# Layer-0 attention softmax: moving the probability copies to ScalarE and taking the exponential of every third head after its transpose

A Trainium2 kernel in raw Bass, reviewed for correctness before it was run.

## The reference

~~~python
import numpy as np
import jax
import jax.numpy as jnp
def _softmax(x, axis=-1):
    return jax.nn.softmax(x, axis=axis)
def _gelu(x):
    return jax.nn.gelu(x, approximate=True)
def _silu(x):
    return jax.nn.silu(x)
def _sigmoid(x):
    return jax.nn.sigmoid(x)
def _layernorm(x, axis=-1, eps=1e-05):
    m = jnp.mean(x, axis=axis, keepdims=True)
    v = jnp.var(x, axis=axis, keepdims=True)
    return (x - m) / jnp.sqrt(v + eps)
def _scatter_add(tgt, idx, src, axis=0):
    return tgt.at[idx].add(src)
def _segment_sum(src, seg, n):
    return jax.ops.segment_sum(src, seg, n)
kernel_name = 'mk_recurrent_d2_jaxref_r8_f7e1cc'
def setup_inputs(seed: int=0):
    np.random.seed(seed)
    _w = jnp.asarray
    def _L0_attn_setup():
        import jax, jax.numpy as jnp
        import numpy as np
        D_MODEL = 256
        N_HEADS = 16
        HEAD_DIM = D_MODEL // N_HEADS
        BATCH = 2
        SEQ = 256
        def apply_rope(x):
            b, h, t, d = x.shape
            half = d // 2
            pos = jnp.arange(t, dtype=x.dtype)[:, None]
            inv_freq = 1.0 / 10000.0 ** (jnp.arange(half, dtype=x.dtype) / half)
            angles = pos * inv_freq[None, :]
            sin = jnp.sin(angles)[None, None]
            cos = jnp.cos(angles)[None, None]
            x1, x2 = (x[..., :half], x[..., half:])
            return jnp.concatenate([x1 * cos - x2 * sin, x1 * sin + x2 * cos], axis=-1)
        key = jax.random.key(seed)
        ks = jax.random.split(key, 5)
        scale = 1.0 / np.sqrt(D_MODEL)
        x = jax.random.normal(ks[0], (BATCH, SEQ, D_MODEL), dtype=jnp.float32)
        Wq = jax.random.normal(ks[1], (D_MODEL, D_MODEL), dtype=jnp.float32) * scale
        Wk = jax.random.normal(ks[2], (D_MODEL, D_MODEL), dtype=jnp.float32) * scale
        Wv = jax.random.normal(ks[3], (D_MODEL, D_MODEL), dtype=jnp.float32) * scale
        Wo = jax.random.normal(ks[4], (D_MODEL, D_MODEL), dtype=jnp.float32) * scale
        return {'x': x, 'Wq': Wq, 'Wk': Wk, 'Wv': Wv, 'Wo': Wo}
    _L0_attn_in = _L0_attn_setup()
    def _L0_ffn_setup():
        import jax, jax.numpy as jnp
        import numpy as np
        ALPHA = 1.702
        LIMIT = 7.0
        TOP_K = 4
        B, S, H = (1, 128, 256)
        E, D = (16, 256)
        key = jax.random.key(seed)
        ks = jax.random.split(key, 7)
        s = 0.02
        return {'hidden_states': jax.random.normal(ks[0], (B, S, H), dtype=jnp.float32), 'router_weight': jax.random.normal(ks[1], (E, H), dtype=jnp.float32) * s, 'router_bias': jax.random.normal(ks[2], (E,), dtype=jnp.float32) * s, 'gate_up_proj': jax.random.normal(ks[3], (E, H, 2 * D), dtype=jnp.float32) * s, 'gate_up_proj_bias': jax.random.normal(ks[4], (E, 2 * D), dtype=jnp.float32) * s, 'down_proj': jax.random.normal(ks[5], (E, D, H), dtype=jnp.float32) * s, 'down_proj_bias': jax.random.normal(ks[6], (E, H), dtype=jnp.float32) * s}
    _L0_ffn_in = _L0_ffn_setup()
    def _L1_attn_setup():
        import jax, jax.numpy as jnp
        import numpy as np
        B, N, E = (4, 512, 256)
        H_DIM = 256
        HEADS = 16
        DH = H_DIM // HEADS
        LN_EPS = 1e-05
        def _heads(t):
            b, n, _ = t.shape
            return t.reshape(b, n, HEADS, DH).transpose(0, 2, 1, 3)
        def _layernorm(x, g, b):
            mu = jnp.mean(x, axis=-1, keepdims=True)
            var = jnp.mean(jnp.square(x - mu), axis=-1, keepdims=True)
            return (x - mu) * jax.lax.rsqrt(var + LN_EPS) * g + b
        key = jax.random.key(seed)
        ks = jax.random.split(key, 10)
        s = 1.0 / np.sqrt(E)
        so = 1.0 / np.sqrt(H_DIM)
        return {'x': jax.random.normal(ks[0], (B, N, E), jnp.float32), 'Wqk': jax.random.normal(ks[1], (E, H_DIM), jnp.float32) * s, 'bqk': jnp.zeros((H_DIM,), jnp.float32), 'Wv': jax.random.normal(ks[2], (E, H_DIM), jnp.float32) * s, 'bv': jnp.zeros((H_DIM,), jnp.float32), 'Wu': jax.random.normal(ks[3], (E, H_DIM), jnp.float32) * s, 'bu': jnp.zeros((H_DIM,), jnp.float32), 'Wo': jax.random.normal(ks[4], (H_DIM, E), jnp.float32) * so, 'bo': jnp.zeros((E,), jnp.float32), 'ln_g': jnp.ones((H_DIM,), jnp.float32), 'ln_b': jnp.zeros((H_DIM,), jnp.float32)}
    _L1_attn_in = _L1_attn_setup()
    def _L1_ffn_setup():
        import jax, jax.numpy as jnp
        import numpy as np
        B, S, H = (1, 128, 256)
        E = 32
        K = 4
        I = 96
        SI = 512
        WSCALE = 0.02
        key = jax.random.key(seed)
        ks = jax.random.split(key, 8)
        inp = {'hidden_states': jax.random.normal(ks[0], (B, S, H), jnp.float32), 'router_w': jax.random.normal(ks[1], (H, E), jnp.float32) * WSCALE, 'w_gate': jax.random.normal(ks[2], (E, H, I), jnp.float32) * WSCALE, 'w_up': jax.random.normal(ks[3], (E, H, I), jnp.float32) * WSCALE, 'w_down': jax.random.normal(ks[4], (E, I, H), jnp.float32) * WSCALE, 'ws_gate': jax.random.normal(ks[5], (H, SI), jnp.float32) * WSCALE, 'ws_up': jax.random.normal(ks[6], (H, SI), jnp.float32) * WSCALE, 'ws_down': jax.random.normal(ks[7], (SI, H), jnp.float32) * WSCALE}
        return inp
    _L1_ffn_in = _L1_ffn_setup()
    _d = {'L0_attn_x': _L0_attn_in['x'], 'L0_attn_Wq': _L0_attn_in['Wq'], 'L0_attn_Wk': _L0_attn_in['Wk'], 'L0_attn_Wv': _L0_attn_in['Wv'], 'L0_attn_Wo': _L0_attn_in['Wo'], 'L0_ffn_router_weight': _L0_ffn_in['router_weight'], 'L0_ffn_router_bias': _L0_ffn_in['router_bias'], 'L0_ffn_gate_up_proj': _L0_ffn_in['gate_up_proj'], 'L0_ffn_gate_up_proj_bias': _L0_ffn_in['gate_up_proj_bias'], 'L0_ffn_down_proj': _L0_ffn_in['down_proj'], 'L0_ffn_down_proj_bias': _L0_ffn_in['down_proj_bias'], 'L1_attn_Wqk': _L1_attn_in['Wqk'], 'L1_attn_bqk': _L1_attn_in['bqk'], 'L1_attn_Wv': _L1_attn_in['Wv'], 'L1_attn_bv': _L1_attn_in['bv'], 'L1_attn_Wu': _L1_attn_in['Wu'], 'L1_attn_bu': _L1_attn_in['bu'], 'L1_attn_Wo': _L1_attn_in['Wo'], 'L1_attn_bo': _L1_attn_in['bo'], 'L1_attn_ln_g': _L1_attn_in['ln_g'], 'L1_attn_ln_b': _L1_attn_in['ln_b'], 'L1_ffn_router_w': _L1_ffn_in['router_w'], 'L1_ffn_w_gate': _L1_ffn_in['w_gate'], 'L1_ffn_w_up': _L1_ffn_in['w_up'], 'L1_ffn_w_down': _L1_ffn_in['w_down'], 'L1_ffn_ws_gate': _L1_ffn_in['ws_gate'], 'L1_ffn_ws_up': _L1_ffn_in['ws_up'], 'L1_ffn_ws_down': _L1_ffn_in['ws_down']}
    _x0 = _d['L0_attn_x']
    _d['L0_attn_x'] = jax.random.normal(jax.random.fold_in(jax.random.key(seed), 1), (4, 256, 256), dtype=_x0.dtype)
    del _x0
    return _d
def reference(L0_attn_x, L0_attn_Wq, L0_attn_Wk, L0_attn_Wv, L0_attn_Wo, L0_ffn_router_weight, L0_ffn_router_bias, L0_ffn_gate_up_proj, L0_ffn_gate_up_proj_bias, L0_ffn_down_proj, L0_ffn_down_proj_bias, L1_attn_Wqk, L1_attn_bqk, L1_attn_Wv, L1_attn_bv, L1_attn_Wu, L1_attn_bu, L1_attn_Wo, L1_attn_bo, L1_attn_ln_g, L1_attn_ln_b, L1_ffn_router_w, L1_ffn_w_gate, L1_ffn_w_up, L1_ffn_w_down, L1_ffn_ws_gate, L1_ffn_ws_up, L1_ffn_ws_down):
    def _L0_attn_ref(x, Wq, Wk, Wv, Wo):
        import jax, jax.numpy as jnp
        import numpy as np
        D_MODEL = 256
        N_HEADS = 16
        HEAD_DIM = D_MODEL // N_HEADS
        BATCH = 2
        SEQ = 256
        def apply_rope(x):
            b, h, t, d = x.shape
            half = d // 2
            pos = jnp.arange(t, dtype=x.dtype)[:, None]
            inv_freq = 1.0 / 10000.0 ** (jnp.arange(half, dtype=x.dtype) / half)
            angles = pos * inv_freq[None, :]
            sin = jnp.sin(angles)[None, None]
            cos = jnp.cos(angles)[None, None]
            x1, x2 = (x[..., :half], x[..., half:])
            return jnp.concatenate([x1 * cos - x2 * sin, x1 * sin + x2 * cos], axis=-1)
        b, t, _ = x.shape
        def proj(W):
            y = jnp.einsum('btd,ed->bte', x, W)
            return y.reshape(b, t, N_HEADS, HEAD_DIM).transpose(0, 2, 1, 3)
        q = apply_rope(proj(Wq))
        k = apply_rope(proj(Wk))
        v = proj(Wv)
        scores = jnp.einsum('bhqd,bhkd->bhqk', q, k) / np.sqrt(HEAD_DIM)
        causal = jnp.tril(jnp.ones((t, t), dtype=bool))
        scores = jnp.where(causal[None, None], scores, -jnp.inf)
        attn = jax.nn.softmax(scores, axis=-1)
        out = jnp.einsum('bhqk,bhkd->bhqd', attn, v)
        out = out.transpose(0, 2, 1, 3).reshape(b, t, D_MODEL)
        return jnp.einsum('btd,ed->bte', out, Wo)
    def _L0_ffn_ref(hidden_states, router_weight, router_bias, gate_up_proj, gate_up_proj_bias, down_proj, down_proj_bias):
        import jax, jax.numpy as jnp
        import numpy as np
        ALPHA = 1.702
        LIMIT = 7.0
        TOP_K = 4
        B, S, H = (1, 128, 256)
        E, D = (16, 256)
        batch, seq, hdim = hidden_states.shape
        x = hidden_states.reshape(-1, hdim)
        T = x.shape[0]
        logits = x @ router_weight.T + router_bias
        top_val, top_idx = jax.lax.top_k(logits, TOP_K)
        top_val = jax.nn.softmax(top_val, axis=-1)
        router_scores = jnp.zeros_like(logits).at[jnp.arange(T)[:, None], top_idx].set(top_val)
        gate_up = jnp.einsum('th,ehd->etd', x, gate_up_proj) + gate_up_proj_bias[:, None, :]
        gate = gate_up[..., ::2]
        up = gate_up[..., 1::2]
        gate = jnp.minimum(gate, LIMIT)
        up = jnp.clip(up, -LIMIT, LIMIT)
        glu = gate * jax.nn.sigmoid(gate * ALPHA)
        out = jnp.einsum('etd,edh->eth', (up + 1.0) * glu, down_proj) + down_proj_bias[:, None, :]
        out = out * router_scores.T[:, :, None]
        out = out.sum(axis=0)
        return out.reshape(batch, seq, hdim)
    def _L1_attn_ref(x, Wqk, bqk, Wv, bv, Wu, bu, Wo, bo, ln_g, ln_b):
        import jax, jax.numpy as jnp
        import numpy as np
        B, N, E = (4, 512, 256)
        H_DIM = 256
        HEADS = 16
        DH = H_DIM // HEADS
        LN_EPS = 1e-05
        def _heads(t):
            b, n, _ = t.shape
            return t.reshape(b, n, HEADS, DH).transpose(0, 2, 1, 3)
        def _layernorm(x, g, b):
            mu = jnp.mean(x, axis=-1, keepdims=True)
            var = jnp.mean(jnp.square(x - mu), axis=-1, keepdims=True)
            return (x - mu) * jax.lax.rsqrt(var + LN_EPS) * g + b
        q = x @ Wqk + bqk
        k = x @ Wqk + bqk
        v = jax.nn.silu(x @ Wv + bv)
        u = jax.nn.silu(x @ Wu + bu)
        q = jax.nn.elu(_heads(q))
        kh = jax.nn.elu(_heads(k))
        vh = _heads(v)
        kv = jnp.einsum('bhnd,bhne->bhde', kh, vh)
        out = jnp.einsum('bhnd,bhde->bhne', q, kv)
        out = out.transpose(0, 2, 1, 3).reshape(x.shape[0], x.shape[1], H_DIM)
        out = _layernorm(out, ln_g, ln_b)
        out = u * out
        return out @ Wo + bo
    def _L1_ffn_ref(hidden_states, router_w, w_gate, w_up, w_down, ws_gate, ws_up, ws_down):
        import jax, jax.numpy as jnp
        import numpy as np
        B, S, H = (1, 128, 256)
        E = 32
        K = 4
        I = 96
        SI = 512
        WSCALE = 0.02
        b, s, h = hidden_states.shape
        x = hidden_states.reshape(-1, h)
        T = x.shape[0]
        shared = jax.nn.silu(x @ ws_gate) * (x @ ws_up) @ ws_down
        logits = x @ router_w
        probs = jax.nn.softmax(logits.astype(jnp.float32), axis=-1)
        topw, topi = jax.lax.top_k(probs, K)
        topw = topw / jnp.sum(topw, axis=-1, keepdims=True)
        topw = topw.astype(hidden_states.dtype)
        combine = jnp.zeros((T, E), hidden_states.dtype).at[jnp.arange(T)[:, None], topi].add(topw)
        g = jnp.einsum('th,ehi->eti', x, w_gate)
        u = jnp.einsum('th,ehi->eti', x, w_up)
        hmid = jax.nn.silu(g) * u
        routed = jnp.einsum('eti,te,eih->th', hmid, combine, w_down)
        return (shared + routed).reshape(b, s, h)
    x = L0_attn_x
    xn = _layernorm(x, axis=-1)
    s = _L0_attn_ref(xn, L0_attn_Wq, L0_attn_Wk, L0_attn_Wv, L0_attn_Wo)
    g = _silu(_L0_ffn_ref(xn, L0_ffn_router_weight, L0_ffn_router_bias, L0_ffn_gate_up_proj, L0_ffn_gate_up_proj_bias, L0_ffn_down_proj, L0_ffn_down_proj_bias))
    x = x + s * g
    xn = _layernorm(x, axis=-1)
    s = _L1_attn_ref(xn, L1_attn_Wqk, L1_attn_bqk, L1_attn_Wv, L1_attn_bv, L1_attn_Wu, L1_attn_bu, L1_attn_Wo, L1_attn_bo, L1_attn_ln_g, L1_attn_ln_b)
    g = _silu(_L1_ffn_ref(xn, L1_ffn_router_w, L1_ffn_w_gate, L1_ffn_w_up, L1_ffn_w_down, L1_ffn_ws_gate, L1_ffn_ws_up, L1_ffn_ws_down))
    x = x + s * g
    return x
_drawn_inputs = setup_inputs
def setup_inputs(seed=0):
    import zlib
    import numpy as np
    out = dict(_drawn_inputs(seed))
    spreads = {'L1_attn_bqk': (0.0, 0.8),
     'L1_attn_bv': (0.0, 0.8),
     'L1_attn_bu': (0.0, 0.8),
     'L1_attn_bo': (0.0, 0.8),
     'L1_attn_ln_g': (1.0, 0.6),
     'L1_attn_ln_b': (0.0, 0.8)}
    factors = {'L0_attn_Wq': 8.0,
     'L0_attn_Wk': 8.0,
     'L0_attn_Wv': 8.0,
     'L0_attn_Wo': 8.0,
     'L0_ffn_router_weight': 8.0,
     'L0_ffn_router_bias': 8.0,
     'L0_ffn_gate_up_proj': 8.0,
     'L0_ffn_gate_up_proj_bias': 8.0,
     'L0_ffn_down_proj': 8.0,
     'L0_ffn_down_proj_bias': 8.0,
     'L1_attn_Wqk': 7.711,
     'L1_attn_Wv': 8.0,
     'L1_attn_Wu': 7.894,
     'L1_attn_Wo': 7.315,
     'L1_ffn_router_w': 8.0,
     'L1_ffn_w_gate': 8.0,
     'L1_ffn_w_up': 8.0,
     'L1_ffn_w_down': 8.0,
     'L1_ffn_ws_gate': 7.484,
     'L1_ffn_ws_up': 7.381,
     'L1_ffn_ws_down': 7.391}
    for name, (base, spread) in spreads.items():
        noise = np.random.default_rng([zlib.crc32(name.encode()), seed]).standard_normal(out[name].shape)
        drawn = base * np.exp(spread * noise) if base else spread * noise
        out[name] = jnp.asarray(drawn.astype(out[name].dtype))
    for name, factor in factors.items():
        out[name] = (out[name] * factor).astype(out[name].dtype)
    return out
~~~

## The kernel before

This version passed the check below.

Parts that the change does not touch are left out, as marked.

~~~python
import concourse.bass as bass
from concourse import mybir
from contextlib import ExitStack
P = 128
D = 256
KD = D // P
TOK = 1024
NTT = TOK // P
TOPK = 4
HEADS, DH = 16, 16
BATCH, SEQ = 4, 256
HALF = 8
MASKED = 1.0e30
E0, F0 = 16, 256
E1, F1 = 32, 96
SH = 512
LIMIT, ALPHA = 7.0, 1.702
EPS = 1e-5
PARTS = 2.0 ** 15
HALF_ROWS = P // 2
def tiles_needed(experts, rows):
    parts = (TOK * TOPK + experts * (rows - 1)) // rows
    return -(-parts * rows // P)
NT0, NT1 = tiles_needed(E0, P), tiles_needed(E1, HALF_ROWS)
C_ID, C_IOTA, C_TOK, C_MASK, C_TRI, C_BD, C_PMOD, C_PART, C_HALF, C_END = (0, 128, 256, 264, 520, 648, 776, 777, 778, 779)
C_COS, C_SIN, C_ALL = C_END, C_END + 2 * SEQ, C_END + 4 * SEQ
# ... lines 27 to 46 left out
def build_program(nc, x, consts, wqkv0, wo0, wr0, rb0, gub0, dnb0, gu0, dn0,
                  wqvu1, b768, wo1, lnrow, bo1, wr1, gu1, dn1, wsgu, wsdn, out):
    f32, bf16, fp16, i32, u32 = mybir.dt.float32, mybir.dt.bfloat16, mybir.dt.float16, mybir.dt.int32, mybir.dt.uint32
    ALU, ACT, AX = mybir.AluOpType, mybir.ActivationFunctionType, mybir.AxisListType
    ctx = ExitStack()
    with ctx:
        def sb(name, shape, dt=f32):
            return ctx.enter_context(nc.sbuf_tensor(name, shape, dt))
        def sem(name):
            return ctx.enter_context(nc.semaphore(name))
        xn_dram = [nc.dram_tensor(f"xn_rows{n}", (TOK, D), f32, kind="Internal").ap() for n in (0, 1)]
        ys_dram = [nc.dram_tensor(f"sorted_rows{n}", (nt * P, D), f32, kind="Internal").ap()
# ... lines 59 to 193 left out
        ps = ctx.enter_context(nc.psum_tensor("ps", [P, 8, 512], f32))
# ... lines 195 to 244 left out
                    self.dn_copied_act = sem("second_down_copied_act")
                    self.hT_done = sem("hidden_turned")
                    self.hT_ready = sem("hT_ready")
                self.sig_ready = sem(f"sigmoid_ready{n}")
                if n == 0:
                    self.h1_ready = sem("half_gated")
                self.h_ready = sem(f"hidden_ready{n}")
                self.y_done = sem(f"down_done{n}")
                self.y_ready = sem(f"weighted_ready{n}")
                self.y_stored = [sem(f"weighted_stored{n}_{j}") for j in range(4)]
                if n == 1:
                    self.f_ready = sem("expert_sum_ready")
                    self.fsig_ready = sem("expert_sum_sigmoid")
                    self.g_done = sem("block_rows_ready")
        L = [Layer(0), Layer(1)]
        (s_rope, s_vst, s_sc, s_mx, s_exp, s_pT, s_pTr, s_pTa, s_pv, s_otr, s_oa, s_rec, s_on,
         s_oT, s_oTr, s_wo, s_s, s_fe, s_sil) = map(sem, (
            "rope_done", "v_columns_ready", "scores_done", "min_ready", "probs_ready", "probsT_done", "probsT_ready", "probsT_ready_act", "half_attended",
            "attn_copied", "attn_turned_back", "recip_ready", "attn_ready", "attnT_done", "attnT_ready",
            "wo_done", "s_read", "half_tanh", "gated"))
        s_four = [sem(f"four_rows_{j}") for j in range(4)]
        s_sum = sem("rows_summed")
        s_heads = [sem(f"heads_placed_{a}") for a in range(2)]
        s_x1 = sem("x1_ready")
        s_x1n = sem("x1_stats")
        s_nmr = sem("shift_ready")
        s_a1h = sem("a1_normalised")
        s_rst = sem("rope_steps")
        s_a1n, s_qe, s_f1, s_gate1 = map(sem, (
            "a1_gated", "q_exp", "routed_sum", "gate1_ready"))
        s_z, s_e, s_row1, s_qT1, s_qT1r, s_kv, s_kvr, s_o1, s_a1, s_a1T, s_a1Tr, s_wo1, s_s1, s_shd, s_shsig, s_shr, s_sdn = map(sem, (
            "z_ready", "rows_gated", "rows1_ready", "q1T_done", "q1T_ready", "kv_done", "kv_ready", "o1_done",
            "a1_ready", "a1T_done", "a1T_ready", "wo1_done", "s1_ready",
# ... lines 278 to 287 left out
        def run_tiles(s, stages):
            def slot4(work):
                return lambda t, j: work(t, t % 4)
            run_steps(s.NT, 4, [(lag, every, slot4(work)) for lag, every, work in stages])
        def run_double_tiles(stages):
            for g in range(NT1 // 4 + max(lag for lag, _ in stages)):
                for lag, work in stages:
                    if 0 <= g - lag < NT1 // 4:
                        work(g - lag)
        def run_pairs(stages):
            run_steps(BATCH * HEADS // 2, BATCH * HEADS // 2, stages)
        def logits_bank(s, p):
            return (2, 3, 4, 4)[p] if s.n else (2, 3, 6, 7)[p]
        def pairs(s, i):
            return wbs[i][:, 0:12 * s.NT].rearrange("p (h n j) -> p h n j", h=2, j=2)
        def narrow_bank(s, i):
            return 5 + i % 2 if s.n else 4 + i % 2
        MIXED = (("up", 0), ("up", 1), ("keys", 0), ("up", 2), ("keys", 1), ("queries", 0), ("up", 3), ("keys", 2),
                 ("queries", 1), ("up", 4), ("keys", 3), ("queries", 2), ("up", 5), ("queries", 3))
        def place_head(eng, half, n):
            q, r, f = n // 8, n // 2 % 4, n % 2
            head = HALF * (4 * q + r)
            eng.dma_start(heads_qk[half][32 * r + HALF * f:32 * r + HALF * (f + 1), :, q, :],
                          qkT[head:head + HALF, half, f, :, :]).then_inc(s_heads[half], 16)
        EARLY_ROWS = ((0, 4), (4, 6), (6, 8))
        ONCE = BATCH * HEADS // 2
        block = ctx.enter_context(nc.Block())
        @block.sync
        def _(sp):
            x_rows = x.rearrange("(t p) d -> p t d", p=P)
            sp.dma_start(xr[:, 0:4, :], x_rows[:, 0:4, :]).then_inc(s_x[0], 16)
            sp.dma_start(cst[:, 0:P], consts[:, 0:P]).then_inc(s_id, 16)
            sp.dma_start(xr[:, 4:8, :], x_rows[:, 4:8, :]).then_inc(s_x[1], 16)
            sp.dma_start(wqkv_sb[:, :, 3 * D:3 * D + E0], wr0).then_inc(s_wr, 16)
            sp.dma_start(cst[:, P:], consts[:, P:C_END]).then_inc(s_cst, 16)
            sp.dma_start(rb0_sb[:, :], rb0.partition_broadcast(P)).then_inc(s_rb, 16)
            sp.dma_start(wqkv_sb[:, :, 0:3 * D], wqkv0).then_inc(s_wqkv, 16)
            sp.wait_ge(s_pool, 1)
            for j in range(3):
                sp.dma_start(bias_f[32 * j:32 * j + E0, 0:2 * F0], gub0).then_inc(s_bias, 16)
# ... lines 328 to 331 left out
            for c in range(4):
                e = slice(c * 4, c * 4 + 4)
                sp.dma_start(dn0_sb.rearrange("p (e n) -> p e n", e=E0)[:, e, :], dn0[:, e, :]).then_inc(s_dn0, 16)
            def store_xn(s):
# ... lines 336 to 358 left out
            def store_tiles(s):
# ... lines 360 to 363 left out
                def place_heads(half, k):
                    if k == 0:
                        sp.wait_ge(s_rope, NTT // 2 * (half + 1))
                    for n in (3 * k, 3 * k + 1):
                        place_head(sp, half, n)
# ... lines 369 to 388 left out
            for n, gate_ups, downs in ((1, (0,), (0,)), (3, (1,), (1,)), (5, (), (2, 3)), (7, (), (4, 5)), (9, (2,), (6,)), (11, (3,), (7,)), (13, (4,), ())):
                sp.wait_ge(s_pv, n)
                for c in gate_ups:
                    gate_up_columns(c)
                for c in downs:
                    down_rows(c)
            sp.wait_ge(s_sc, BATCH * HEADS)
            for c in (5, 6, 7):
                gate_up_columns(c)
            sp.wait_ge(s_sum, BATCH)
            sp.wait_ge(s_pv, 4 * BATCH)
            sp.dma_start(wsgu_sb, wsgu).then_inc(s_tab1, 16)
            sp.dma_start(wsdn_sb, wsdn).then_inc(s_tab1, 16)
# ... lines 402 to 411 left out
        def _(po):
            chain = [0]
            def link(ins):
                chain[0] += 1
                ins.then_inc(s_pool, 1)
                po.wait_ge(s_pool, chain[0])
            def gather_tiles(s):
                ge(po, s.xn_stored, 16 * NTT)
                po.wait_ge(s.lists, 1)
                def gather(t):
                    if s.n == 0:
                        if t >= 4:
                            po.wait_ge(s.xgT_done, t - 3)
                        to, full = xg[:, t % 4, :], s.xg_full[t % 4]
                    else:
                        if t == 4:
                            po.wait_ge(s_wo, BATCH)
                            po.wait_ge(s_mx, 2 * BATCH * HEADS)
                        if t >= 8:
                            po.wait_ge(s.xgT_done, t - 7)
                        to, full = xg1[t % 8], s.xg_full[t // 2 % 4]
                    po.indirect_dma_start(to, None, xn_dram[s.n],
                                          bass.IndirectOffsetOnAxis(ap=gidx[:, t:t + 1], axis=0))\
                      .then_inc(full, 16)
                for t in range(4):
                    gather(t)
                for t in range(4, s.NT):
                    gather(t)
                    if s.n == 0 and t == 7:
                        po.wait_ge(s.lists, 3)
                        po.wait_ge(s.wide_read, NTT)
                        po.wait_ge(s_dn0, 80)
                    if s.n == 0 and t >= 7 and (t - 7) % 3 == 0 and (t - 7) // 3 < NTT:
                        rotate((t - 7) // 3)
                    if s.n == 0 and t in (33, 44):
                        a = t // 44
                        po.wait_ge(s_heads[a], 16 * 32)
                        po.memset(vst[:, 4 * a:4 * a + 4, :, DH:DH + 1], 1.0).then_inc(s_vst, 1)
                        po.memset(vst[:, 4 * a:4 * a + 4, :, DH + 1:], 0.0).then_inc(s_vst, 1)
            def rotate(i):
                at = slice(i % 2 * P, (i % 2 + 1) * P)
                ct, st = (rope_cs[:, c, :, at].unsqueeze(1).broadcast_to([P, 2, 2, P]) for c in range(2))
                raw = qkT[:, i // 4, :, :, i % 4 * P:(i % 4 + 1) * P]
# ... lines 455 to 457 left out
                po.wait_ge(s_rst, 2 * i + 2)
                po.tensor_tensor(raw[:, 0, :, :], raw[:, 0, :, :], rtmp[:, 1, :, :], ALU.subtract)
                po.tensor_tensor(raw[:, 1, :, :], raw[:, 1, :, :], rtmp[:, 0, :, :], ALU.add).then_inc(s_rope, 1)
                po.wait_ge(s_rope, i + 1)
            def gather_four(i):
                ge(po, s_f1, i - 3)
# ... lines 464 to 468 left out
            def gather_back(s):
                po.wait_ge(s.wexp_out, 2 + BATCH)
                for b in range(BATCH):
                    for r in range(2):
# ... lines 473 to 483 left out
            po.wait_ge(s_cst, 16)
            po.tensor_scalar(iota_m[:, :, :], iota.unsqueeze(2).broadcast_to([P, P, 2]), -63.5, None, ALU.add).then_inc(s_tab, 1)
            po.tensor_scalar(iota_t[:, :, :], iota[:, 0:P // 2].unsqueeze(2).broadcast_to([P, P // 2, 2]), float(P), None, ALU.mult).then_inc(s_tab, 1)
            po.wait_ge(s_wqkv, 16)
            for w in range(2):
# ... lines 489 to 502 left out
        def _(ac):
# ... lines 504 to 506 left out
            def turned(s, i):
                ac.wait_ge(s.xT_done, i + 1)
                ac.activation(s.xnT[:, :, i * P:(i + 1) * P],
                              ps[:, i % 2, 0:D].rearrange("p (k t) -> p k t", k=KD), ACT.Copy).then_inc(s.xnT_ready, 1)
            def narrow(s, i):
                ac.wait_ge(s.nar_done, i + 1)
                to = v_rows[:, i, :] if s.n == 0 else u1r[:, i, :]
                ac.activation(to, ps[:, narrow_bank(s, i), 0:D], ACT.Copy).then_inc(s.nar_read, 1)
            def wide(s, i):
                ac.wait_ge(s.wide_done, i + 1)
                if s.n == 0:
                    ac.activation(qkT[:, i // 4, i % 4 // 2, i % 2, :], ps[:, 4 + i % 4, :], ACT.Copy).then_inc(s.wide_read, 1)
                else:
                    ac.activation(rows1[:, 0:2, i, :], ps[:, 4 + i % 4, :].rearrange("p (w n) -> p w n", w=2), ACT.Copy)\
                      .then_inc(s.wide_read, 1)
            def top_exp(s):
                ac.wait_ge(s.lg_read, NTT // 2 + 1)
                ac.activation(wraw[:, :, :], wraw[:, :, :], ACT.Exp).then_inc(s.wexp_out, 1)
            def turn_and_project(s):
                if s.n == 0:
# ... lines 527 to 545 left out
                for upto in columns:
                    for i in upto:
                        ac.wait_ge(s.eq_ready, i + 1)
                        ac.activation(bmat[:, i, :, 0:s.NT, :], eqt[:, i, :, 0:s.NT, :], ACT.Copy, scale=tokid[:, i:i + 1]).then_inc(s.b_ready, 1)
                    if copied == s.n + 1 and s.n == 1:
                        top_exp(s)
# ... lines 552 to 559 left out
            def value_columns(i):
                if i % 4 == 0:
                    ac.wait_ge(s_vst, (2, 8)[i // 4])
                ac.activation(vst[:, i, :, 0:DH], v_rows[:, i, :].rearrange("p (h d) -> p h d", d=DH), ACT.Copy).then_inc(s_vst, 1)
            def tiles(s):
                def turn(t, j):
# ... lines 566 to 586 left out
                def copy_down(p):
                    t = 2 * p + 1
                    if p == 0:
                        ac.wait_ge(s_w1, 256)
                        ac.wait_ge(s.lists, 2)
                        ac.wait_ge(s_wo, BATCH)
                    if p == 1:
                        ac.wait_ge(s.xT_done, NTT)
# ... lines 595 to 598 left out
                    e = ac.snap(second_owner[t % 4], min_val=0, max_val=s.E - 1)
                    ac.activation(dn_second[t % 4], dn1_sb[:, bass.ds(e * D, D)], ACT.Copy).then_inc(s.dn_copied_act, 1)
                def weigh_two(p):
                    for t in (2 * p, 2 * p + 1):
# ... lines 603 to 614 left out
                def place_heads(t, j):
                    if 15 <= t < 26 or 27 <= t < 38:
                        half, k = t // 27, t - (15, 27)[t // 27]
                        if k == 0:
                            ac.wait_ge(s_rope, NTT // 2 * (half + 1))
                        if 3 * k + 2 < 32:
                            place_head(ac, half, 3 * k + 2)
                def bias_rows(t, j):
                    if t == 14:
                        ac.wait_ge(s.rank_done, 4 + NTT)
                        ac.activation(wt_turned, ps[:, 4, :].bitcast(bf16), ACT.Copy).then_inc(s.wexp_out, 1)
                    if t in (17, 19, 21, 23):
                        b = (t - 17) // 2
# ... lines 628 to 652 left out
                    def copy_second(g):
                        copy_down(2 * g + 1)
                    def weigh_first(g):
                        weigh_two(2 * g)
                    def weigh_second(g):
                        weigh_two(2 * g + 1)
                    def silu_rows(g):
                        if g < NTT:
                            row_silu(g, 0)
                    run_double_tiles([(0, turn_four), (1, copy_second), (2, weigh_second), (0, gate_four), (2, silu_rows), (1, weigh_first), (0, copy_first)])
            turn_and_project(L[0])
            tiles(L[0])
            def probs(half):
                def work(p, j):
                    h = 2 * p + half
                    ac.wait_ge(s_mx, h * 2 + 2)
                    for tt, cols in ((0, slice(0, P)), (1, slice(P, 3 * P))):
                        ins = ac.activation(pr[h % len(pr)][:, cols], pr[h % len(pr)][:, cols], ACT.Exp,
                                            bias=mxs[:, h % len(pr), tt:tt + 1], scale=-1.0)
                    ins.then_inc(s_exp, 1)
                return work
            def probs_turned_act(p, j):
                ac.wait_ge(s_pT, 2 * p + 2)
                if p >= 4:
                    ac.wait_ge(s_pv, p // 2 - 1)
                ac.activation(prT[2 * p % 8 + 1], ps[:, 5, 0:3 * P], ACT.Copy).then_inc(s_pTa, 1)
            def attended(n, j):
                ac.wait_ge(s_pv, n + 1)
                if n >= 2:
                    ac.wait_ge(s_oa, n // 2)
                ac.activation(otb[:, n % 2 * SEQ:(n % 2 + 1) * SEQ], ps[:, 6, n % 2 * SEQ:(n % 2 + 1) * SEQ], ACT.Copy).then_inc(s_otr, 1)
            def turned0(n, j):
                ac.wait_ge(s_oT, n + 1)
                ac.activation(oTs[:, n % 2, :], ps[:, 7, 0:SEQ], ACT.Copy).then_inc(s_oTr, 1)
            def gate_tanh(b, j):
                ac.wait_ge(s_sum, b + 1)
                ac.activation(ftanh, fsum[:, 2 * b:2 * b + 2, :], ACT.Tanh, scale=0.5).then_inc(s_fe, 1)
            def turned_rows(*tiles):
                return lambda n, j: [turned(L[1], i) for i in tiles]
            run_pairs([(13, 8, lambda b, j: gate_tanh(b, j) if b < BATCH - 1 else None), (1, 1, probs(1)), (2, 1, probs_turned_act),
                       (8, 4, turned0), (0, 1, probs(0)), (4, 2, attended),
                       (33, ONCE, turned_rows(0, 1)), (34, ONCE, turned_rows(2, 3)), (34, ONCE, lambda n, j: gate_tanh(BATCH - 1, j)),
                       (37, ONCE, turned_rows(4, 5))])
            turn_and_project(L[1])
            tiles(L[1])
            ac.wait_ge(s_z, 3 * NTT)
            for b in range(BATCH):
                ac.activation(qexp[:, 2 * b:2 * b + 2, :], q1r[:, 2 * b:2 * b + 2, :], ACT.Exp).then_inc(s_qe, 1)
            def shared(n):
                ac.wait_ge(s_shd, n + 1)
# ... lines 703 to 705 left out
            for what, n in MIXED:
                if what == "up":
                    shared(n)
                elif what == "keys":
                    ac.wait_ge(s_qT1, n + 1)
                    ac.activation(q1T[:, :, n * SEQ:(n + 1) * SEQ], ps[:, 4 + n % 2, :].rearrange("p (g t) -> p g t", g=2), ACT.Copy)\
                      .then_inc(s_qT1r, 1)
                else:
# ... lines 714 to 736 left out
        def _(pe):
# ... lines 738 to 765 left out
            def wide(s, i, parts=range(KD)):
                if i == 0 and s.n == 0:
                    pe.wait_ge(s_pool, 3)
                if s.n == 1 and i < 4:
                    pe.wait_ge((s.lg_read, s.nar_read, s.nar_read, s_s)[i], (4, 7, 8, BATCH)[i])
                elif i < 4:
                    pe.wait_ge((s.nar_read, s.nar_read, s.lg_read, s.lg_read)[i], (7, 8, 3, 4)[i])
# ... lines 773 to 1019 left out
                        up_two(2 * g + 1)
                        if g == 0:
                            weights(0, 0)
                    def down_four(g):
                        down_two(2 * g)
                        down_two(2 * g + 1)
                    run_double_tiles([(0, experts_of_four), (0, turn_four), (1, turn_h_four), (0, up_four), (1, down_four)])
            def scores(n, j):
                if n == 0:
                    pe.wait_ge(s_heads[0], 16 * 32)
                    pe.wait_ge(L[0].xgT_ready, NT0)
                    pe.wait_ge(L[0].u_ready, NT0)
                if n == 8:
                    pe.wait_ge(s_heads[1], 16 * 32)
                if n >= 1:
                    pe.wait_ge(s_mx, 8 * n)
                at = n // 4 % 2 * SEQ
                for tt, cols in ((0, slice(0, P)), (1, slice(P, 3 * P))):
                    for r in range(4):
                        rows = slice(32 * r, 32 * r + DH)
                        mm = pe.matmul(ps[:, r, cols], heads_qk[n // 8][rows, 0, n % 4, at + tt * P:at + (tt + 1) * P],
                                       heads_qk[n // 8][rows, 1, n % 4, at:at + (tt + 1) * P], start=True, stop=True)
                        if tt == 1:
                            mm.then_inc(s_sc, 1)
            def dense(n, bank):
                for _ in range(n):
                    pe.matmul(ps[:, bank, :], ones_bf[:, :], ones_bf[:, :].unsqueeze(1).broadcast_to([P, 4, P]), start=True, stop=True)
            pe.wait_ge(s_cbf, 1)
            dense(18, 2)
            route(L[0])
            tiles(L[0])
            pe.wait_ge(s_small1, 48)
            def turn_probs(p, j):
                for h in (2 * p, 2 * p + 1):
                    pe.wait_ge(s_exp, h + 1)
                    if p >= 1:
                        pe.wait_ge((s_pTr, s_pTa)[h % 2], p)
                    for n in range(3):
                        mm = pe.transpose(ps[:, 4 + h % 2, n * P:(n + 1) * P], pr[h % len(pr)][:, n * P:(n + 1) * P], ident)
                    mm.then_inc(s_pT, 1)
            def attend(n, j):
                if n == 0:
                    pe.wait_ge(L[0].y_ready, NT0)
                    pe.wait_ge(s_vst, 6)
                if n == 8:
                    pe.wait_ge(s_vst, 4 + NTT)
                pe.wait_ge(s_pTr, 2 * n + 2)
                pe.wait_ge(s_pTa, 2 * n + 2)
                if n >= 1:
                    pe.wait_ge(s_otr, n)
                for tt in range(2):
                    for r in range(4):
                        o = ps[32 * r:32 * r + 32, 6, n % 2 * SEQ + tt * P:(n % 2 + 1) * SEQ]
                        src = prT[n % 2 * 4 + r]
                        mm = pe.matmul(o, vst[:, n // 4 * 2 + tt, n % 4 * 4 + r, :], src[:, 0:SEQ] if tt == 0 else src[:, SEQ:3 * P],
                                       start=(tt == 0), stop=(tt == 1))
                mm.then_inc(s_pv, 1)
            def turn_back(m, j):
                pe.wait_ge(s_otr, 2 * m + 2)
                if m >= 1:
                    pe.wait_ge(s_oTr, m)
                if m >= 2 and m % 2 == 0:
                    pe.wait_ge(s_s, m // 2)
                for tt in range(2):
                    for q in range(2):
                        mm = pe.transpose(ps[:, 7, tt * SEQ + q * P:tt * SEQ + (q + 1) * P], otb[:, q * SEQ + tt * P:q * SEQ + (tt + 1) * P], ident)
                mm.then_inc(s_oa, 1)
            def turn_rows(m, j):
                pe.wait_ge(s_on, m + 1)
                for tt in range(2):
                    mm = pe.transpose(ps[:, 7, tt * P:(tt + 1) * P], ost[:, tt, :], ident)
                mm.then_inc(s_oT, 1)
            def project0(tt):
                def work(b, j):
                    if tt == 0:
                        pe.wait_ge(s_oTr, b * 2 + 2)
                    for k in range(KD):
                        mm = pe.matmul(ps[:, 7, tt * D:(tt + 1) * D], oTs[:, k, tt * P:(tt + 1) * P], wo0_sb[:, k, :],
                                       start=(k == 0), stop=(k == KD - 1))
                    if tt == 1:
                        mm.then_inc(s_wo, 1)
                return work
            def rows_ahead(turns, routers):
                def work(n, j):
                    if 0 in turns:
                        pe.wait_ge(s_mx, 4 * BATCH * HEADS // 2)
                    for i in turns:
                        turn(L[1], i)
                    for i in routers:
                        router(L[1], i)
                return work
            run_pairs([(0, 2, lambda n, j: scores(n, j) if n >= 1 else None), (2, 1, turn_probs), (8, 4, turn_rows),
                       (13, 8, project0(0)), (13, 8, project0(1)), (7, 4, turn_back), (4, 2, attend),
                       (33, ONCE, rows_ahead((0, 1), ())), (34, ONCE, rows_ahead((2, 3), ())), (35, ONCE, rows_ahead((), (0, 1))),
                       (36, ONCE, rows_ahead((), (2, 3))), (37, ONCE, rows_ahead((4, 5), (4, 5)))])
            route(L[1])
            tiles(L[1])
            def shared_up(n):
                h, m = n // 4, n % 4
                if n >= 2:
                    pe.wait_ge(s_shr, n - 1)
# ... lines 1121 to 1189 left out
        def _(ve):
            chain = [0]
            second = [[ve.alloc_register(f"second_expert{n}_{j}") for j in range(4)] for n in range(2)]
            def link(ins):
                chain[0] += 1
                ins.then_inc(s_dve, 1)
                ve.wait_ge(s_dve, chain[0])
            def variances(s, h):
# ... lines 1198 to 1203 left out
                link(ins)
                ve.tensor_scalar(sd[:, 4 * h:4 * h + 4], mv[:, 4 * h:4 * h + 4, 1], EPS, None, ALU.add).then_inc(s.ve_ready, 1)
            def rows_normal(s, t0, t1, step):
                ve.wait_ge(s.sd_ready, step)
# ... lines 1208 to 1211 left out
            def picks(s, p):
                E = s.E
# ... lines 1214 to 1244 left out
            def route(s):
                E, NT = s.E, s.NT
# ... lines 1247 to 1273 left out
                def tile_owners():
                    link(ve.tensor_scalar(nts[:, 0:E], enda[:, 0:E], 1.0 / part_rows, (tokid[:, 0:1], halfid)[s.n], ALU.mult, ALU.is_lt))
                    link(ve.tensor_reduce(texcol[:, :], nts[:, 0:E], AX.X, ALU.add))
                    ve.tensor_scalar(texcol[:, :], texcol[:, :], float(E - 1), None, ALU.min).then_inc(s.ab_ready, 1)
                    ve.tensor_scalar(slotu[s.n][:, :], slotf[:, :], 63.5, None, ALU.add).then_inc(s_dve, 1)
                    chain[0] += 1
                def lists_rows():
# ... lines 1281 to 1298 left out
                if s.n == 0:
                    ins = ve.tensor_scalar(selc[:, :], ps[0:96, 3, 384:384 + NT], pmod[0:96, :], None, ALU.is_equal)
                ins.then_inc(s.lists, 1)
                if s.n == 0:
                    bias_parts()
# ... lines 1304 to 1324 left out
            def bias_weights(t, j):
# ... lines 1326 to 1335 left out
                if t == 13:
                    with nc.allow_low_precision("the weights in three parts of bf16, exact to fp32"):
                        link(ve.tensor_copy(wt_parts[:, :, 0:3, 1, :], wt_rest.unsqueeze(2).broadcast_to([P, NTT, 3, E0])))
                        ve.tensor_tensor(wt_parts[:, :, 3, :, :], wt_rest.unsqueeze(2).broadcast_to([P, NTT, 2, E0]),
                                         wt_parts[:, :, 0:2, 1, :], ALU.subtract).then_inc(L[0].ab_ready, 1)
            def weights(s):
                NT = s.NT
                def weight_columns(i):
                    for h in range(2):
                        ins = ve.tensor_tensor(pairs(s, i)[:, h, :, :].rearrange("p (a t) j -> p a t j", a=3),
                                               eqt[:, i, h, 0:NT, :].unsqueeze(1).broadcast_to([P, 3, NT, 2]),
                                               wq[:, i, h, :, :].unsqueeze(2).broadcast_to([P, 3, NT, 2]), ALU.mult)
                    ins.then_inc(s.ab_ready, 1)
                def work(t, j):
                    for i in ((range(6), (6, 7), ()), (range(NTT), (), ()))[s.n][t] if t < 3 else ():
                        weight_columns(i)
                    if t == (3, 2)[s.n]:
                        ve.wait_ge(s.rank_done, 3 + NTT)
                        link(ve.tensor_reduce(wtile[:, 0:NT], ps[:, 7, D:D + 3 * NT].rearrange("p (a t) -> p t a", a=3), AX.X, ALU.add))
                        ve.tensor_scalar(wtile[:, 0:NT], wtile[:, 0:NT], (0.5 / PARTS, 1.0 / PARTS)[s.n], None, ALU.mult).then_inc(s.lists, 1)
                return work
            def tiles(s):
                F = s.F
# ... lines 1359 to 1465 left out
            variances(L[0], 1)
            rows_normal(L[0], 4, NTT, 2)
            ve.wait_ge(s_cst, 16)
            ve.tensor_copy(tri_bf[:, :], cst[:, C_TRI:C_TRI + P]).then_inc(s_cbf, 1)
            route(L[0])
            tiles(L[0])
            def smallest(p, j):
                for h in (2 * p, 2 * p + 1):
                    ve.wait_ge(s_sc, h + 1)
                    if h >= len(pr):
                        ve.wait_ge(s_pT, h - len(pr) + 1)
                    for tt, cols in ((0, slice(0, P)), (1, slice(P, 3 * P))):
                        ve.tensor_tensor_reduce(out=pr[h % len(pr)][:, cols], in0=ps[:, h % 4, cols], in1=maskz[:, (1 - tt) * P:2 * P],
                                                scale=1.0, scalar=3.0e38, op0=ALU.add, op1=ALU.min,
                                                accum_out=mxs[:, h % len(pr), tt:tt + 1]).then_inc(s_mx, 1)
            def probs_turned(p, j):
                ve.wait_ge(s_pT, 2 * p + 1)
                if p >= 4:
                    ve.wait_ge(s_pv, p // 2 - 1)
                ve.tensor_copy(prT[2 * p % 8], ps[:, 4, 0:3 * P]).then_inc(s_pTr, 1)
            def scale_rows(n, j):
                ve.wait_ge(s_oa, n + 1)
                o = ps[:, 7, :].rearrange("p (t h d) -> p t h d", t=2, d=32)
                ve.reciprocal(rec[:, :, :], o[:, :, :, DH]).then_inc(s_rec, 1)
                ve.wait_ge(s_rec, n + 1)
                ve.tensor_tensor(ost.rearrange("p t (h d) -> p t h d", d=DH), o[:, :, :, 0:DH],
                                 rec[:, :, :].unsqueeze(3).broadcast_to([P, 2, HALF, DH]), ALU.mult).then_inc(s_on, 1)
            def row_sums(b, j):
                for c in range(4):
                    ve.wait_ge(s_four[c], 32 * (b + 1))
                rows = slice(2 * b, 2 * b + 2)
                ve.tensor_tensor(fsum[:, rows, :], fsum[:, rows, :], fsum2[:, rows, :], ALU.add).then_inc(s_sum, 1)
            def gate0(b, j):
                ve.wait_ge(s_fe, b + 1)
                ve.scalar_tensor_tensor(out=fsil, in0=ftanh, scalar=1.0, in1=fsum[:, 2 * b:2 * b + 2, :], op0=ALU.add, op1=ALU.mult).then_inc(s_sil, 1)
            def residual(b, j):
                ve.wait_ge(s_sil, b + 1)
                ve.wait_ge(s_wo, b + 1)
                ve.scalar_tensor_tensor(out=fsil, in0=fsil, scalar=0.5, in1=ps[:, 7, :].rearrange("p (t n) -> p t n", t=2),
                                        op0=ALU.mult, op1=ALU.mult).then_inc(s_s, 1)
            def add_residual(b, j):
                ve.wait_ge(s_s, b + 1)
                rows = xr[:, bass.ds(b * 2, 2), :]
                ve.tensor_tensor(rows, rows, fsil, ALU.add).then_inc(s_x1, 1)
            def row_stats(b, j):
                ve.wait_ge(s_x1, b + 1)
                for tt in range(2):
                    ve.bn_stats(bnst[:, bass.ds(b * 2 + tt, 1), :].rearrange("p o n -> p (o n)"),
                                xr[:, bass.ds(b * 2 + tt, 1), :].rearrange("p o n -> p (o n)")).then_inc(s_x1n, 1)
            def row_moments(n):
                t0, t1 = EARLY_ROWS[n]
                ve.wait_ge(s_x1n, t1)
                for i in range(t0, t1):
                    ins = ve.bn_aggr(mv[:, i, :], bnst[:, i, :])
                link(ins)
                ve.tensor_scalar(sd[:, t0:t1], mv[:, t0:t1, 1], EPS, None, ALU.add).then_inc(L[1].ve_ready, 1)
            def rows_ahead(n):
                t0, t1 = EARLY_ROWS[n]
                ve.wait_ge(L[1].sd_ready, n + 1)
                for i in range(t0, t1):
                    ve.tensor_scalar(xn[:, i, :], xr[:, i, :], mv[:, i, 0:1], rstd[:, i:i + 1], ALU.subtract, ALU.mult)\
                      .then_inc(L[1].xn_ready, 1)
            def first(work):
                return lambda b, j: work(b, j) if b < BATCH - 1 else None
            run_pairs([(0, 1, smallest), (2, 1, probs_turned), (13, 8, first(gate0)), (17, 8, row_stats), (13, 8, residual), (15, 8, add_residual),
                       (7, 4, scale_rows), (12, 8, first(row_sums)),
                       (30, ONCE, lambda n, j: row_moments(0)), (32, ONCE, lambda n, j: rows_ahead(0)),
                       (33, ONCE, lambda n, j: row_moments(1)), (33, ONCE, lambda n, j: row_sums(BATCH - 1, j)),
                       (35, ONCE, lambda n, j: rows_ahead(1)),
                       (36, ONCE, lambda n, j: choices(L[1], 0)), (36, ONCE, lambda n, j: gate0(BATCH - 1, j))])
            row_moments(2)
            picks(L[1], 1)
            rows_ahead(2)
            route(L[1])
            tiles(L[1])
            def elu(b):
                two = slice(2 * b, 2 * b + 2)
                ve.wait_ge(s_qe, b + 1)
                link(ve.tensor_scalar(qexp[:, two, :], qexp[:, two, :], 1.0, -1.0, ALU.min, ALU.add))
                ve.scalar_tensor_tensor(out=q1r[:, two, :], in0=q1r[:, two, :], scalar=0.0, in1=qexp[:, two, :],
# ... lines 1546 to 1577 left out
            link(ins)
            ve.tensor_scalar(sd[:, :], mv[:, :, 1], EPS, None, ALU.add).then_inc(L[1].ve_ready, 1)
            ve.wait_ge(L[1].sd_ready, 4)
            link(ve.reciprocal(rstd[:, :], sd[:, :]))
            ve.scalar_tensor_tensor(out=nmr[:, :], in0=mv[:, :, 0], scalar=-1.0, in1=rstd[:, :], op0=ALU.mult, op1=ALU.mult)\
              .then_inc(s_nmr, 1)
            def mark(ins):
                chain[0] += 1
                ins.then_inc(s_dve, 1)
                return chain[0]
            done = {}
# ... lines 1589 to 1592 left out
            def affine_shift(i):
                ve.wait_ge(s_dve, done["scale", i])
                ve.tensor_tensor(a1r[:, i, :], a1r[:, i, :], shift1[i // 4][:, i % 4, :], ALU.add).then_inc(s_a1n, 1)
            def finish_bias(i):
# ... lines 1597 to 1624 left out
def kernel(**inputs):
# ... lines 1626 to 1661 left out
    args = [nc.dram_tensor("in_" + k, v.shape, mybir.dt.from_np(v.dtype), kind="ExternalInput").ap() for k, v in arrays.items()]
    args.append(nc.dram_tensor("out", (TOK, D), mybir.dt.float32, kind="ExternalOutput").ap())
# ... lines 1664 to 1667 left out
~~~

## The change

The change rebalances the layer-0 attention pipeline between VectorE and ScalarE. VectorE stops copying transposed probabilities out of PSUM, and ScalarE now evacuates banks 4 and 5 for every head. For heads with `h % 3 == 2`, VectorE subtracts the row minimum in place, TensorE transposes the shifted scores, and ScalarE applies `Exp` with scale -1 during the evacuation it must do anyway, which saves a separate exponential pass. The helpers `minima_upto` and `exps_upto` turn head numbers into the new, uneven semaphore counts, and `s_pTr` is dropped.

~~~diff
--- before.py
+++ after.py
@@ -256,11 +256,11 @@
                     self.f_ready = sem("expert_sum_ready")
                     self.fsig_ready = sem("expert_sum_sigmoid")
                     self.g_done = sem("block_rows_ready")
         L = [Layer(0), Layer(1)]
-        (s_rope, s_vst, s_sc, s_mx, s_exp, s_pT, s_pTr, s_pTa, s_pv, s_otr, s_oa, s_rec, s_on,
+        (s_rope, s_vst, s_sc, s_mx, s_exp, s_pT, s_pTa, s_pv, s_otr, s_oa, s_rec, s_on,
          s_oT, s_oTr, s_wo, s_s, s_fe, s_sil) = map(sem, (
-            "rope_done", "v_columns_ready", "scores_done", "min_ready", "probs_ready", "probsT_done", "probsT_ready", "probsT_ready_act", "half_attended",
+            "rope_done", "v_columns_ready", "scores_done", "min_ready", "probs_ready", "probsT_done", "probsT_ready", "half_attended",
             "attn_copied", "attn_turned_back", "recip_ready", "attn_ready", "attnT_done", "attnT_ready",
             "wo_done", "s_read", "half_tanh", "gated"))
         s_four = [sem(f"four_rows_{j}") for j in range(4)]
         s_sum = sem("rows_summed")
@@ -308,8 +308,14 @@
             q, r, f = n // 8, n // 2 % 4, n % 2
             head = HALF * (4 * q + r)
             eng.dma_start(heads_qk[half][32 * r + HALF * f:32 * r + HALF * (f + 1), :, q, :],
                           qkT[head:head + HALF, half, f, :, :]).then_inc(s_heads[half], 16)
+        def shifted(h):
+            return h % 3 == 2
+        def minima_upto(heads):
+            return 2 * heads + sum(shifted(h) for h in range(heads))
+        def exps_upto(heads):
+            return heads - sum(shifted(h) for h in range(heads))
         EARLY_ROWS = ((0, 4), (4, 6), (6, 8))
         ONCE = BATCH * HEADS // 2
         block = ctx.enter_context(nc.Block())
         @block.sync
@@ -425,9 +431,9 @@
                         to, full = xg[:, t % 4, :], s.xg_full[t % 4]
                     else:
                         if t == 4:
                             po.wait_ge(s_wo, BATCH)
-                            po.wait_ge(s_mx, 2 * BATCH * HEADS)
+                            po.wait_ge(s_mx, minima_upto(BATCH * HEADS))
                         if t >= 8:
                             po.wait_ge(s.xgT_done, t - 7)
                         to, full = xg1[t % 8], s.xg_full[t // 2 % 4]
                     po.indirect_dma_start(to, None, xn_dram[s.n],
@@ -664,19 +670,25 @@
             tiles(L[0])
             def probs(half):
                 def work(p, j):
                     h = 2 * p + half
-                    ac.wait_ge(s_mx, h * 2 + 2)
+                    if shifted(h):
+                        return
+                    ac.wait_ge(s_mx, minima_upto(h) + 2)
                     for tt, cols in ((0, slice(0, P)), (1, slice(P, 3 * P))):
                         ins = ac.activation(pr[h % len(pr)][:, cols], pr[h % len(pr)][:, cols], ACT.Exp,
                                             bias=mxs[:, h % len(pr), tt:tt + 1], scale=-1.0)
                     ins.then_inc(s_exp, 1)
                 return work
             def probs_turned_act(p, j):
-                ac.wait_ge(s_pT, 2 * p + 2)
-                if p >= 4:
-                    ac.wait_ge(s_pv, p // 2 - 1)
-                ac.activation(prT[2 * p % 8 + 1], ps[:, 5, 0:3 * P], ACT.Copy).then_inc(s_pTa, 1)
+                for h in (2 * p, 2 * p + 1):
+                    ac.wait_ge(s_pT, h + 1)
+                    if p >= 4:
+                        ac.wait_ge(s_pv, p // 2 - 1)
+                    if shifted(h):
+                        ac.activation(prT[h % 8], ps[:, 4 + h % 2, 0:3 * P], ACT.Exp, scale=-1.0).then_inc(s_pTa, 1)
+                    else:
+                        ac.activation(prT[h % 8], ps[:, 4 + h % 2, 0:3 * P], ACT.Copy).then_inc(s_pTa, 1)
             def attended(n, j):
                 ac.wait_ge(s_pv, n + 1)
                 if n >= 2:
                     ac.wait_ge(s_oa, n // 2)
@@ -1031,9 +1043,9 @@
                     pe.wait_ge(L[0].u_ready, NT0)
                 if n == 8:
                     pe.wait_ge(s_heads[1], 16 * 32)
                 if n >= 1:
-                    pe.wait_ge(s_mx, 8 * n)
+                    pe.wait_ge(s_mx, minima_upto(4 * n))
                 at = n // 4 % 2 * SEQ
                 for tt, cols in ((0, slice(0, P)), (1, slice(P, 3 * P))):
                     for r in range(4):
                         rows = slice(32 * r, 32 * r + DH)
@@ -1050,11 +1062,14 @@
             tiles(L[0])
             pe.wait_ge(s_small1, 48)
             def turn_probs(p, j):
                 for h in (2 * p, 2 * p + 1):
-                    pe.wait_ge(s_exp, h + 1)
+                    if shifted(h):
+                        pe.wait_ge(s_mx, minima_upto(h + 1))
+                    else:
+                        pe.wait_ge(s_exp, exps_upto(h + 1))
                     if p >= 1:
-                        pe.wait_ge((s_pTr, s_pTa)[h % 2], p)
+                        pe.wait_ge(s_pTa, h - 1)
                     for n in range(3):
                         mm = pe.transpose(ps[:, 4 + h % 2, n * P:(n + 1) * P], pr[h % len(pr)][:, n * P:(n + 1) * P], ident)
                     mm.then_inc(s_pT, 1)
             def attend(n, j):
@@ -1062,10 +1077,9 @@
                     pe.wait_ge(L[0].y_ready, NT0)
                     pe.wait_ge(s_vst, 6)
                 if n == 8:
                     pe.wait_ge(s_vst, 4 + NTT)
-                pe.wait_ge(s_pTr, 2 * n + 2)
-                pe.wait_ge(s_pTa, 2 * n + 2)
+                pe.wait_ge(s_pTa, 4 * n + 4)
                 if n >= 1:
                     pe.wait_ge(s_otr, n)
                 for tt in range(2):
                     for r in range(4):
@@ -1101,9 +1115,9 @@
                 return work
             def rows_ahead(turns, routers):
                 def work(n, j):
                     if 0 in turns:
-                        pe.wait_ge(s_mx, 4 * BATCH * HEADS // 2)
+                        pe.wait_ge(s_mx, minima_upto(BATCH * HEADS))
                     for i in turns:
                         turn(L[1], i)
                     for i in routers:
                         router(L[1], i)
@@ -1477,13 +1491,13 @@
                     for tt, cols in ((0, slice(0, P)), (1, slice(P, 3 * P))):
                         ve.tensor_tensor_reduce(out=pr[h % len(pr)][:, cols], in0=ps[:, h % 4, cols], in1=maskz[:, (1 - tt) * P:2 * P],
                                                 scale=1.0, scalar=3.0e38, op0=ALU.add, op1=ALU.min,
                                                 accum_out=mxs[:, h % len(pr), tt:tt + 1]).then_inc(s_mx, 1)
-            def probs_turned(p, j):
-                ve.wait_ge(s_pT, 2 * p + 1)
-                if p >= 4:
-                    ve.wait_ge(s_pv, p // 2 - 1)
-                ve.tensor_copy(prT[2 * p % 8], ps[:, 4, 0:3 * P]).then_inc(s_pTr, 1)
+                    if shifted(h):
+                        ve.wait_ge(s_mx, minima_upto(h) + 2)
+                        for tt, cols in ((0, slice(0, P)), (1, slice(P, 3 * P))):
+                            ins = ve.tensor_scalar(pr[h % len(pr)][:, cols], pr[h % len(pr)][:, cols], mxs[:, h % len(pr), tt:tt + 1], None, ALU.subtract)
+                        ins.then_inc(s_mx, 1)
             def scale_rows(n, j):
                 ve.wait_ge(s_oa, n + 1)
                 o = ps[:, 7, :].rearrange("p (t h d) -> p t h d", t=2, d=32)
                 ve.reciprocal(rec[:, :, :], o[:, :, :, DH]).then_inc(s_rec, 1)
@@ -1526,9 +1540,9 @@
                     ve.tensor_scalar(xn[:, i, :], xr[:, i, :], mv[:, i, 0:1], rstd[:, i:i + 1], ALU.subtract, ALU.mult)\
                       .then_inc(L[1].xn_ready, 1)
             def first(work):
                 return lambda b, j: work(b, j) if b < BATCH - 1 else None
-            run_pairs([(0, 1, smallest), (2, 1, probs_turned), (13, 8, first(gate0)), (17, 8, row_stats), (13, 8, residual), (15, 8, add_residual),
+            run_pairs([(0, 1, smallest), (13, 8, first(gate0)), (17, 8, row_stats), (13, 8, residual), (15, 8, add_residual),
                        (7, 4, scale_rows), (12, 8, first(row_sums)),
                        (30, ONCE, lambda n, j: row_moments(0)), (32, ONCE, lambda n, j: rows_ahead(0)),
                        (33, ONCE, lambda n, j: row_moments(1)), (33, ONCE, lambda n, j: row_sums(BATCH - 1, j)),
                        (35, ONCE, lambda n, j: rows_ahead(1)),
~~~

## The check

The check is the build for the chip, then a run in the instruction-level simulator with its race detector on. The run must end, and the outputs must be finite and agree with the reference within bounds. The ways it can end:

A. it passes
B. a data race: two accesses to the same memory (SBUF, PSUM or DRAM) that nothing orders, a PSUM bank conflict among them
C. a semaphore race: a wait that different increments can meet, or an increment or clear that is not ordered with a wait and can change what the wait sees
D. deadlock or hang: instructions wait on each other for ever, whether the build finds the cycle, the simulator stops, or the run times out
E. NaN or inf turns up in an output or on the way
F. wrong values: finite, but they differ from the reference by more than the check allows
G. a read of memory that was never written or still holds another tile's data, or an access out of bounds
H. the build refuses the kernel: no space, an operand or instruction that the hardware rules do not allow, or a check of the builder such as low-precision accumulation
I. the chip stops the program with an error

## The review, before the run

**s_mx counts.** VectorE is the only visible incrementer: two per head, plus one per shifted head. Heads 0 to 3 end at 2, 4, 7 and 9. `minima_upto(h) + 2` gives 6 for head 2 (both reductions done, before its shift) and 9 for head 3. `minima_upto(3)` is 7, the end of head 2's shift. There are 21 shifted heads (2, 5, …, 62), so `minima_upto(64)` is 149. The Pool gather, `scores` and PE `rows_ahead` waits were all rewritten. A leftover 128 would now be met early, but none is visible.

**s_exp counts.** ScalarE issues `probs(1)` at lag 1 before `probs(0)` at lag 0, so heads 0, 1, 2, … come in order. `exps_upto(h + 1)` is used only for unshifted heads and counts exactly through `h`.

**pr and mxs.** For a shifted head, the reductions write both. VectorE waits on its own `s_mx` before the in-place subtraction, which closes the same-engine read-after-write hazard. Only the second subtraction increments, the same pattern as the existing two-part exponential, and VectorE completes in order. PE waits for `minima_upto(h + 1)`, which is that increment. Slot reuse waits on `s_pT >= h - len(pr) + 1`, and that covers `mxs` too.

**PSUM banks 4 and 5.** Head `h` overwrites the bank of head `h - 2`. `pe.wait_ge(s_pTa, h - 1)` means heads 0 to h-2 are copied, because ScalarE copies in head order. Heads 0 and 1 are unshifted, so entry from the expert phase is ordered as before. At step 37 the layer-1 router reuses bank 4; `attend(15)` at step 34 has already waited for `s_pTa >= 64`.

**Banks 0 to 3.** `scores(n)` waits for all reads of heads below 4n. Turning layer-1 rows waits for 149.

**prT.** Head `4n + r` is in slot `n % 2 * 4 + r`, which equals `h % 8`. `attend(n)` waits for `4 * n + 4` copies. Rewriting by pair p waits for `s_pv >= p // 2 - 1`, the attend of the heads eight earlier.

**Lost ordering from removing `probs_turned`.** VectorE no longer sees every `s_pT` and `s_pv`. `residual` for the last batch waits for `s_wo`, so VectorE regains PE's progress before `route(L[1])`. The earlier `rows_ahead(0)` still follows all minima and `scale_rows(6)`. The later DMA into `wsgu_sb` waits for `s_pv` 16, which covers both probability buffers. The buffer declarations are not shown, so an alias that used the dropped wait is the least certain point.

**Deadlock.** `turn_probs(p)` at step p+2 needs copies made by ScalarE at step p+1, and exponentials or shifts from steps up to p+1. `probs_turned_act(p)` needs `attend(p // 2 - 2)`, issued by PE step p. VectorE only loses waits on other engines. No cycle appears.

**Numerics.** The result is exp(-(x - min)), as before. Masked entries stay finite near 1e30 through the transpose and become zero in `Exp`. The FP32 PSUM transpose output implies FP32 `pr`: the Trainium skill's "PSUM — Partial Sum Buffer" says transposes write the input dtype uncast. The denominator still comes from the ones column of `vst`, so no row sum of the exponential is missing.

**Build.** The semaphore tuple and name list both shrink to 18. `tensor_scalar` with a `[P, 1]` scalar and `Exp` without a bias both already occur. The evacuations are 384 columns in one bank.

Least trust: unseen buffer sharing, or an unseen use of the changed semaphores.

Chances: A 88%, B 4%, C 1%, D 2%, E 1%, F 2%, G 0.5%, H 1%, I 0.5%.

Forecast: A

## The result

The version passed the check. It also gave the right result on a Trainium2 chip.

## Which parts matter

Each of these was run through the same check:

- the change without its part at lines 668 to 678 (from `ac.wait_ge(s_mx, h * 2 + 2)`) of the kernel before: failed with a data race ("RaceCondition: Single-core race (core 0) / READ(til) without proper synchronization with prior op WRITE(til) which is DVE instruction #424, but this READ is only synchronized with DVE instructions through #423. / Prior Instruction I-8796 : DVE TensorScalarPtr wait:S[min_ready]>=6 out=[dt.float32@til_set+768:[[5120, 128], [1, 128]]] in=[dt.float32@til_set+768:[[5120, 128], [1, 128]], dt.float32@mxs_set+4:[[12, 128], [1, 1]]] op0=AluOpType.subtract reverse0=False op1=AluOpType.bypass reverse1=False apply_transpose=False is_tensor_scalar_addr=False is_scala")

## Why

The change replaces an even count (two increments of `s_mx` per head) with an uneven one. It holds because each `s_mx` wait shown was rewritten for the new count.

**The in-place shift against ScalarE.** For head 2, VectorE reduces twice, which brings `s_mx` to 6. It waits `ve.wait_ge(s_mx, minima_upto(h) + 2)`, which is 6, then subtracts twice, and the second subtraction brings the count to 7. ScalarE leaves the head alone through `if shifted(h): return`. PE turns it after `pe.wait_ge(s_mx, minima_upto(h + 1))`, which is 7.

The run without lines 668 to 678 decides this place. It restores `ac.wait_ge(s_mx, h * 2 + 2)` for every head, and for head 2 that wait is met at 6, before the shift. The race names a subtraction with `wait:S[min_ready]>=6`. Only head 2 waits for 6, since head 5 waits for 13. The reader is "only synchronized with DVE instructions through #423", one short of the write. The printed text does not name the reader; the old exponential of head 2 fits, while PE waits for 7.

The same run restores the old `probs_turned_act`, so it does not test that part by itself. By count, its 32 increments of `s_pTa` could never meet the last attend's 64. No run reached that point.

**VectorE against itself.** The subtraction reads `mxs` and `pr`, which the reductions just before it wrote. The wait on its own `s_mx` orders them. The Trainium skill's "VectorE: DVE Perf Modes" reports a `[P,1]` statistic read stale without such a wait. Dropping it was not run.

**Score banks 0 to 3.** `pe.wait_ge(s_mx, minima_upto(4 * n))` asks for 9 at n = 1. The old `8 * n` would be met at 8, with head 3's second reduction still to read bank 3. That slip was not run.

**Banks 4 and 5.** ScalarE now makes every copy, in head order. `pe.wait_ge(s_pTa, h - 1)` therefore proves that head h - 2 has left the bank head h will overwrite. The old operand `p` would, for head 3, ask for one copy and prove only head 0. Not run.

**prT.** Slot `h % 8` last held head h - 8, used by attend `p // 2 - 2`. The wait `ac.wait_ge(s_pv, p // 2 - 1)` covers that attend, and it now guards even heads too. `pe.wait_ge(s_pTa, 4 * n + 4)` covers the four heads attend n reads.

**Values.** The subtraction rounds x - min, and `scale=-1.0` negates it exactly. The old path computed min - x inside the activation, so both give the same argument if the transpose moves FP32 values unchanged. The tool text shows `pr` as `dt.float32`, and `MASKED` is the finite 1.0e30.

**Not settled.** The buffer declarations are among the left-out lines, so how the end of this phase is ordered against any shared space is shown only by the pass. No timing is given, so whether the change is faster is unknown.

## On a chip

Nothing printed here shows whether the simulator's race detector checks the order of two VectorE instructions where the second reads the first's `[P,1]` result: the skill page on VectorE reports stale reads there on trn2 unless something such as a semaphore separates them, and here `ve.wait_ge(s_mx, minima_upto(h) + 2)` does. Nor is it shown whether the simulator models the table error of `Exp`, which the ScalarE skill page measures as well above fp32 rounding. This version also gave the right result on a Trainium2 chip.

## The review in hindsight

The forecast was right. The deciding step was counting `s_mx` as an uneven sequence, "Heads 0 to 3 end at 2, 4, 7 and 9", and holding each wait against it. The value 6 that it gave for head 2 is the one in the tool's race message. Its inference that `pr` is FP32 is confirmed by the same message.

One sentence is looser than the rest: "A leftover 128 would now be met early". The arithmetic is right, since `minima_upto(55)` is 128. The review did not ask whether an early pass would matter there. The Pool wait follows `po.wait_ge(s_wo, BATCH)`, and PE raises `s_wo` to 4 only after turning every head, so that place is covered anyway. By count, the waits where an old value would have hurt are `8 * n` in `scores`, at 8 against 9, and `h * 2 + 2` on ScalarE, the one in the run above.

Its deadlock paragraph also skips VectorE's slot wait `s_pT, h - len(pr) + 1`. The printed access pattern of `mxs`, 12 elements per partition at two per head, points to six slots. By that wait pair p needs the turning of pair p - 3 and nothing later, so the conclusion stands.

## What to carry to other kernels

When a change makes some trips add an extra increment to a shared semaphore, recompute every wait on it from the new running total, and look for an old formula that is met early. Every engine that used to read the buffer at the old count must now be ordered with a new in-place step, for instance by a wait for its count, or leave that buffer alone; the run with the old ScalarE code raced on that step's write. When the second of two instructions on VectorE reads a `[P,1]` value that the first wrote, expect a semaphore wait between them.
